# How the GpSimd queue waits before the accumulate DMA that forms the hidden-row remainder

A Trainium2 kernel in raw Bass, reviewed for correctness before it was run.

## The reference

~~~python
import numpy as np
import jax
import jax.numpy as jnp
def _softmax(x, axis=-1):
    return jax.nn.softmax(x, axis=axis)
def _gelu(x):
    return jax.nn.gelu(x, approximate=True)
def _silu(x):
    return jax.nn.silu(x)
def _sigmoid(x):
    return jax.nn.sigmoid(x)
def _layernorm(x, axis=-1, eps=1e-05):
    m = jnp.mean(x, axis=axis, keepdims=True)
    v = jnp.var(x, axis=axis, keepdims=True)
    return (x - m) / jnp.sqrt(v + eps)
def _scatter_add(tgt, idx, src, axis=0):
    return tgt.at[idx].add(src)
def _segment_sum(src, seg, n):
    return jax.ops.segment_sum(src, seg, n)
kernel_name = 'mk_xattn_ffn_d1_seqx_r4_d18965'
def setup_inputs(seed: int=0):
    np.random.seed(seed)
    _w = jnp.asarray
    def _rec_inputs():
        import jax
        import jax.numpy as jnp
        _rk = jax.random.key(seed)
        x = 7.22e-05 + 1 * jax.random.normal(jax.random.fold_in(_rk, 1), (4, 512, 512), jnp.float32)
        _lenS = 512 - jax.random.randint(jax.random.fold_in(_rk, 7), (4,), 0, max(1, 512 // 4) + 1, jnp.int32)
        _lenS2 = 512 - jax.random.randint(jax.random.fold_in(_rk, 8), (4,), 0, max(1, 512 // 4) + 1, jnp.int32)
        _ctx_1024P = jax.random.normal(jax.random.fold_in(_rk, 11), (4, 16, 256), jnp.float32)
        _ctx_1024c = jax.random.dirichlet(jax.random.fold_in(_rk, 511), 0.3 * jnp.ones((16,), jnp.float32), (4, 512))
        _ctx_1024t = jnp.einsum('bsk,bkd->bsd', _ctx_1024c, _ctx_1024P)
        _ctx_1024t = _ctx_1024t * jax.lax.rsqrt(jnp.mean(jnp.square(_ctx_1024t)) + 1e-12) * 0.953939
        ctx_1024 = 2.81802e-05 + 1.00001 * (_ctx_1024t + 0.3 * jax.random.normal(jax.random.fold_in(_rk, 611), (4, 512, 256), jnp.float32))
        return (x, ctx_1024)
    x, ctx_1024 = _rec_inputs()
    def _L0_xattn_setup():
        import jax, jax.numpy as jnp
        import numpy as np
        key = jax.random.key(seed)
        ks = jax.random.split(key, 6)
        B, L, N, C, D = (8, 128, 512, 256, 128)
        return {'teacher_logits': jax.random.normal(ks[0], (B, L, N), dtype=jnp.float32), 'teacher_features': jax.random.normal(ks[1], (B, N, C), dtype=jnp.float32), 'Wq': jax.random.normal(ks[2], (D, C), dtype=jnp.float32) * (1.0 / np.sqrt(C)), 'bq': jnp.zeros((D,), dtype=jnp.float32), 'Wk': jax.random.normal(ks[3], (D, C), dtype=jnp.float32) * (1.0 / np.sqrt(C)), 'bk': jnp.zeros((D,), dtype=jnp.float32)}
    _L0_xattn_all = _L0_xattn_setup()
    _L0_xattn_in = {k: v for k, v in _L0_xattn_all.items() if k in ('Wq', 'bq', 'Wk', 'bk')}
    del _L0_xattn_all
    def _L0_ffn_setup():
        import jax, jax.numpy as jnp
        import numpy as np
        _FP8_MAX = 448.0
        _BLOCK = 32
        _EPS = 1e-30
        def _mx_dequant(t):
            rows, feat = t.shape
            blocks = t.reshape(rows, feat // _BLOCK, _BLOCK)
            max_abs = jnp.max(jnp.abs(blocks), axis=-1)
            scales = jnp.maximum(max_abs / _FP8_MAX, _EPS)
            q = (blocks / scales[..., None]).astype(jnp.float8_e4m3fn).astype(jnp.float32)
            return (q * scales[..., None]).reshape(rows, feat)
        def _mx_linear(x2d, w):
            return _mx_dequant(x2d) @ _mx_dequant(w).T
        key = jax.random.key(seed)
        k1, k2, k3, k4 = jax.random.split(key, 4)
        B, S, H, I = (2, 256, 512, 2048)
        return {'x': jax.random.normal(k1, (B, S, H), dtype=jnp.float32), 'gate_w': jax.random.normal(k2, (I, H), dtype=jnp.float32) * 0.02, 'up_w': jax.random.normal(k3, (I, H), dtype=jnp.float32) * 0.02, 'down_w': jax.random.normal(k4, (H, I), dtype=jnp.float32) * 0.02}
    _L0_ffn_all = _L0_ffn_setup()
    _L0_ffn_in = {k: v for k, v in _L0_ffn_all.items() if k in ('gate_w', 'up_w', 'down_w')}
    del _L0_ffn_all
    return {'x': x, 'ctx_1024': ctx_1024, 'L0_xattn_Wq': _L0_xattn_in['Wq'], 'L0_xattn_bq': _L0_xattn_in['bq'], 'L0_xattn_Wk': _L0_xattn_in['Wk'], 'L0_xattn_bk': _L0_xattn_in['bk'], 'L0_ffn_gate_w': _L0_ffn_in['gate_w'], 'L0_ffn_up_w': _L0_ffn_in['up_w'], 'L0_ffn_down_w': _L0_ffn_in['down_w']}
def reference(x, ctx_1024, L0_xattn_Wq, L0_xattn_bq, L0_xattn_Wk, L0_xattn_bk, L0_ffn_gate_w, L0_ffn_up_w, L0_ffn_down_w):
    import jax
    import jax.numpy as jnp
    def _L0_xattn_ref(teacher_logits, teacher_features, Wq, bq, Wk, bk):
        import jax, jax.numpy as jnp
        import numpy as np
        query = jnp.einsum('bnc,dc->bnd', teacher_features, Wq) + bq
        key = jnp.einsum('bnc,dc->bnd', teacher_features, Wk) + bk
        energy = jnp.einsum('bnd,bmd->bnm', query, key)
        attention = jax.nn.softmax(energy, axis=-1)
        x_m = jnp.einsum('bln,bmn->blm', teacher_logits, attention)
        return x_m
    def _L0_ffn_ref(x, gate_w, up_w, down_w):
        import jax, jax.numpy as jnp
        import numpy as np
        _FP8_MAX = 448.0
        _BLOCK = 32
        _EPS = 1e-30
        def _mx_dequant(t):
            rows, feat = t.shape
            blocks = t.reshape(rows, feat // _BLOCK, _BLOCK)
            max_abs = jnp.max(jnp.abs(blocks), axis=-1)
            scales = jnp.maximum(max_abs / _FP8_MAX, _EPS)
            q = (blocks / scales[..., None]).astype(jnp.float8_e4m3fn).astype(jnp.float32)
            return (q * scales[..., None]).reshape(rows, feat)
        def _mx_linear(x2d, w):
            return _mx_dequant(x2d) @ _mx_dequant(w).T
        B, S, H = x.shape
        x2d = x.reshape(B * S, H)
        gate = _mx_linear(x2d, gate_w)
        up = _mx_linear(x2d, up_w)
        h = jax.nn.silu(gate) * up
        out = _mx_linear(h, down_w)
        return out.reshape(B, S, H)
    x = x + _L0_xattn_ref(_layernorm(x, axis=-1), ctx_1024, L0_xattn_Wq, L0_xattn_bq, L0_xattn_Wk, L0_xattn_bk)
    x = x + _L0_ffn_ref(_layernorm(x, axis=-1), L0_ffn_gate_w, L0_ffn_up_w, L0_ffn_down_w)
    return x
_drawn_inputs = setup_inputs
def setup_inputs(seed=0):
    import zlib
    import numpy as np
    out = dict(_drawn_inputs(seed))
    spreads = {'L0_xattn_bq': (0.0, 0.1), 'L0_xattn_bk': (0.0, 0.1)}
    factors = {}
    for name, (base, spread) in spreads.items():
        noise = np.random.default_rng([zlib.crc32(name.encode()), seed]).standard_normal(out[name].shape)
        drawn = base * np.exp(spread * noise) if base else spread * noise
        out[name] = jnp.asarray(drawn.astype(out[name].dtype))
    for name, factor in factors.items():
        out[name] = (out[name] * factor).astype(out[name].dtype)
    return out
~~~

## The kernel before

This version passed the check below.

Parts that the change does not touch are left out, as marked.

~~~python
from contextlib import ExitStack, contextmanager
import concourse.bass as bass
from concourse import mybir
F32 = mybir.dt.float32
BF16 = mybir.dt.bfloat16
F16 = mybir.dt.float16
I32 = mybir.dt.int32
ALU = mybir.AluOpType
ACT = mybir.ActivationFunctionType
AX = mybir.AxisListType
P = 128
BLOCK = 32
FP8_MAX = 448.0
TINY = 1e-30
LN_EPS = 1e-5
MAGIC = float(2 ** 20)
MAGIC_FLOOR = 1.5 * 2 ** 14
EXPONENT_BITS = 0x7F800000
X_SCALE = float(2 ** 10)
ROOM = 64.0
TURN_STEPS = 20
SLOT_STEPS = 15
def xattn_ffn(nc, x, ctxT, wqT, bq, wkT, bk, gate_w, up_w, down_w, ident, out):
    B, L, H = x.shape
    C = ctxT.shape[1]
    I = gate_w.shape[0]
    LT = L // P
    HT = H // P
    CT = C // P
    IT = I // P
    CH = I // 512
    RT = B * LT
    UNIT = 2048
    GROUPS = UNIT // 512
    RING = LT
# ... lines 36 to 42 left out
    x1_dram = nc.dram_tensor("x1_dram", (RT, P, H), F32, kind="Internal").ap()
    with ExitStack() as stack:
        def sb(name, shape, dt):
            return stack.enter_context(nc.sbuf_tensor(name, shape, dt))
        def bank(name):
            return stack.enter_context(nc.psum_tensor(name, [P, 512], F32))
        def sem(name):
            return stack.enter_context(nc.semaphore(name))
# ... lines 51 to 54 left out
        X = sb("X", [P, LT, H], F32)
        h = sb("h", [P, RING, UNIT], F32)
        W = [sb(f"W{k}", [P, UNIT], F32) for k in range(3)]
        absW = sb("absW", [P, UNIT], BF16)
        AT = sb("AT", [P, HT, 512], F32)
# ... lines 60 to 70 left out
        NB = UNIT // BLOCK
# ... lines 72 to 95 left out
        XB = H // BLOCK
# ... lines 97 to 104 left out
        XT = R1
# ... lines 106 to 116 left out
        G = [bank(f"G{i}") for i in range(4)]
        TB = [bank(f"TB{i}") for i in range(2)]
        AB = [bank(f"AB{i}") for i in range(2)]
# ... lines 120 to 141 left out
        xm_taken = sem("xm_taken")
        rows0_ready = sem("rows0_ready")
        rows0_v = sem("rows0_v")
        rows0_abs = sem("rows0_abs")
        rows0_d = sem("rows0_d")
        smax_ready = sem("smax_ready")
        umax_ready = sem("umax_ready")
        wv_ready = sem("wv_ready")
        wabs_ready = sem("wabs_ready")
        wabs_used = sem("wabs_used")
        wd_ready = sem("wd_ready")
        turned = sem("turned")
        hi_ready = sem("hi_ready")
        rest_ready = sem("rest_ready")
        lo_ready = sem("lo_ready")
        xs_ready = sem("xs_ready")
        xr_ready = sem("xr_ready")
        xnorm_ready = sem("xnorm_ready")
        xv_ready = sem("xv_ready")
        xabs_ready = sem("xabs_ready")
        xd_ready = sem("xd_ready")
        xhi_ready = sem("xhi_ready")
        xlo_ready = sem("xlo_ready")
        gate_ready = sem("gate_ready")
        unscale_ready = sem("unscale_ready")
        up_ready = sem("up_ready")
        silu_ready = sem("silu_ready")
        h_ready = sem("h_ready")
        hv_ready = sem("hv_ready")
        habs_ready = sem("habs_ready")
        hd_ready = sem("hd_ready")
        hhi_ready = sem("hhi_ready")
        hrest_in = sem("hrest_in")
        hlo_ready = sem("hlo_ready")
        down_ready = sem("down_ready")
        down_taken = sem("down_taken")
        class Steps:
            def __init__(self, s):
                self.s, self.base, self.n, self.turn, self.each = s, 0, 0, 0, 0
            def done(self, instruction):
                instruction.then_inc(self.s, 1)
                self.n += 1
            @property
            def value(self):
                return self.turn * self.each + (self.base + self.n)
            def enter(self, turn, each):
                self.base, self.n, self.turn, self.each = self.base + self.n, 0, turn, each
            def leave(self, turns):
                assert self.n == self.each, (self.n, self.each)
                self.base, self.n, self.turn, self.each = self.base + turns * self.each, 0, 0, 0
        ROWS0 = 2
        def unit(b, k):
            return (0, 1, 3)[k] if isinstance(b, int) and b == 0 else 3 * b + (k + 1)
        UNITS = 3 * B + 1
        def rows0_half(half):
            return (rows0[:, half * UNIT // 2:(half + 1) * UNIT // 2], slice(half * NB // 2, (half + 1) * NB // 2))
        def group(u, g):
            return g % 2, 4 * u + g
        TAIL = RT - RING
        def unit_part(gu, dn, k, g, b):
            if k < 2:
                return gu[:, g, k, b, :]
            return dn[:, 4 * g:4 * g + 4, bass.ds(b * P, P)]
        FIRST, LAST = RING, RT - 1
        def run_slots(slot, fori):
            slot(FIRST, result=False)
            with fori(FIRST + 1, LAST) as r:
                slot(r)
            slot(LAST, last=True)
        def hidden_rows(j):
            return W[(0, 1, 2, 0)[j - TAIL] if isinstance(j, int) and j >= TAIL else 1][:, :]
        hidden_parts = W[2][:, :].bitcast(F16).rearrange("p (a n) -> p a n", a=2)
        def tail_unit(j):
            return UNITS + j - TAIL
        def down_bank(j):
            return AB[(j - TAIL + 1) % 2 if isinstance(j, int) and j >= TAIL else 0]
        def odown_of(j):
            return odown[:, j - TAIL + 1 if isinstance(j, int) and j >= TAIL else 0, :]
        block = stack.enter_context(nc.Block())
        @block.sync
        def _(sp):
            def load_unit(b, k):
                rows = (gate_rows, up_rows, down_rows)[k]
                dst = W[k][:, :] if k == 2 else W[k][:, :].rearrange("p (t n) -> p t n", n=H)
                sp.dma_start(dst, rows[b]).then_inc(w_in[k], 16)
            def store_rows(b):
                sp.wait_ge(xm_taken, LT * b + LT)
                rows = x1_dram[bass.ds(b * LT, LT)].rearrange("t p h -> p t h")
                sp.dma_start(rows, X[:, :, :]).then_inc(x1_written, 16)
            def loads(b):
                sp.wait_ge(turned, group(unit(b - 1, 0), 4)[1])
                load_unit(b, 0)
                sp.wait_ge(xm_ready, LT * b)
                sp.dma_start(ctx_sb[:, :, :], ctx_cols[b]).then_inc(ctx_in, 16)
                store_rows(b - 1)
                sp.wait_ge(x1_written, 16 * b)
                if isinstance(b, int):
                    sp.wait_ge(rows0_ready, LT)
                sp.dma_start(X[:, :, :], x_rows[b]).then_inc(x_in, 16)
                sp.wait_ge(turned, group(unit(b - 1, 1), 4)[1])
                load_unit(b, 1)
                sp.wait_ge(turned, group(unit(b - 1, 2), 4)[1])
                load_unit(b, 2)
            sp.dma_start(ctx_sb[:, :, :], ctx_cols[0]).then_inc(ctx_in, 16)
            load_unit(0, 0)
            for dst, src in ((wq_sb[:, :, :], wqT.rearrange("(t p) d -> p t d", p=P)),
                             (wk_sb[:, :, :], wkT.rearrange("(t p) d -> p t d", p=P)),
                             (bq_sb[:, :], bq), (bk_sb[:, :], bk), (idf[:, :], ident)):
                sp.dma_start(dst, src).then_inc(consts_in, 16)
            sp.dma_start(X[:, :, :], x_rows[0]).then_inc(x_in, 16)
            load_unit(0, 1)
            load_unit(0, 2)
            loads(1)
            with sp.Fori(2, B) as b:
                loads(b)
            sp.wait_ge(turned, group(unit(B - 1, 0), 4)[1])
            sp.dma_start(row_in, x1_dram[FIRST]).then_inc(row_loaded, 16)
            store_rows(B - 1)
            sp.wait_ge(x1_written, 16 * B)
            def turn_row():
                sp.dma_start_transpose(xr[:, :, :].rearrange("p a (t n) -> p (a t) n", n=P),
                                       x_parts.rearrange("p a n -> p (a n)")).then_inc(xr_in, 16)
            def load_row(r):
                sp.dma_start(row_in, x1_dram[r]).then_inc(row_loaded, 16)
            def load_residual(j):
                sp.dma_start(row_out, x1_dram[j]).then_inc(residual_loaded, 16)
            def turn_hidden():
                for part in range(2):
                    sp.dma_start_transpose(hT[:, part, :, :], hidden_parts[:, part, :]).then_inc(hT_in, 16)
            def store_out(j):
                sp.wait_ge(down_taken, j + 1)
                sp.dma_start(out_rows[j], row_out).then_inc(out_written, 16)
            def slot(r):
                if not isinstance(r, int) or r > FIRST:
                    store_out(r - (RING + 1))
                sp.wait_ge(hlo_ready, r - (RING - 1))
                if not isinstance(r, int) or r > FIRST:
                    sp.wait_ge(out_written, 16 * r - 16 * RING)
                load_residual(r - RING)
                turn_hidden()
                if not isinstance(r, int) or r < LAST:
                    sp.wait_ge(xlo_ready, r - (FIRST - 2))
                    sp.wait_ge(up_ready, 4 * r + 4)
                    if not isinstance(r, int) or r < LAST - 1:
                        load_row(r + 2)
                    turn_row()
            sp.wait_ge(xlo_ready, 1)
            load_row(FIRST + 1)
            turn_row()
            slot(FIRST)
            with sp.Fori(FIRST + 1, LAST - 1) as r:
                slot(r)
            slot(LAST - 1)
            slot(LAST)
            for j in range(TAIL - 1, RT):
                store_out(j)
                sp.wait_ge(out_written, 16 * (j + 1))
                if j + 1 < RT:
                    load_residual(j + 1)
        @block.gpsimd
        def _(pool):
            own = Steps(pool_step)
            def carry_wait(n):
                nc.gpsimd.tensor_tensor(pool_idle[:, n:n + 1], mhalf[:, 0:1], mhalf[:, 0:1], ALU.mult)
            def inverse_std(m, n, ready):
                own.done(nc.gpsimd.tensor_scalar(veps[:, 0:n], m[:, :, 1], LN_EPS, 1.0, ALU.add, ALU.mult))
                own.done(nc.gpsimd.tensor_scalar(nmean[:, 0:n], m[:, :, 0], -1.0, 0.0, ALU.mult, ALU.add))
                pool.wait_ge(pool_step, own.value)
                own.done(nc.gpsimd.tensor_tensor(rstd[:, 0:n], veps[:, 0:n], mhalf[:, 0:n], ALU.pow))
                pool.wait_ge(pool_step, own.value)
                nc.gpsimd.tensor_tensor(nmr[:, 0:n], nmean[:, 0:n], rstd[:, 0:n], ALU.mult).then_inc(ready, 1)
            def unit_max(b, k):
                pool.wait_ge(smax_ready, 3 * b + (k + 1))
                carry_wait(1 + k)
                nc.gpsimd.partition_all_reduce(umax[:, k:k + 1], smax[:, k:k + 1], P,
                                               bass.bass_isa.ReduceOp.max).then_inc(umax_ready, 1)
            own.done(nc.gpsimd.memset(mhalf[:, :], -0.5))
            pool.wait_ge(pool_step, own.value)
            unit_max(0, 0)
            pool.wait_ge(stats_ready, 1)
            inverse_std(mv, LT, rstd_ready)
            unit_max(0, 1)
            pool.wait_ge(stats_ready, 2)
            inverse_std(mv, LT, rstd_ready)
            unit_max(0, 2)
            with pool.Fori(1, B) as b:
                own.enter(b - 1, 3)
                unit_max(b, 0)
                pool.wait_ge(stats_ready, b + 2)
                carry_wait(0)
                inverse_std(mv, LT, rstd_ready)
                unit_max(b, 1)
                unit_max(b, 2)
                own.leave(B - 1)
            def row_std(n):
                pool.wait_ge(xs_ready, n + 1)
                carry_wait(0)
                inverse_std(xmv[:, :].unsqueeze(1), 1, xr_ready)
            def hidden_rest(j):
                pool.wait_ge(hhi_ready, j + 1)
                nc.gpsimd.dma_start(hidden_rows(j), hidden_parts[:, 0, :],
                                    accum_op=ALU.add).then_inc(hrest_in, 16)
            row_std(0)
            with pool.Fori(1, RT - FIRST) as n:
                own.enter(n - 1, 3)
                row_std(n)
                hidden_rest(n - 1)
                own.leave(RT - FIRST - 1)
            hidden_rest(TAIL - 1)
        @block.tensor
        def _(pe):
            def turn4(dst, tiles):
                for j, t in enumerate(tiles):
                    last = pe.matmul(dst[:, j * P:(j + 1) * P], t, idf[:, :], is_transpose=True,
                                     start=(j == 0), stop=(j == 3))
                return last
            def turn_group(u, g, tiles):
                which, n = group(u, g)
                if not isinstance(n, int) or n >= 2:
                    pe.wait_ge(lo_ready, n - 1)
                turn4(TB[which], tiles).then_inc(turned, 1)
            def subtract_hi(u, g, hi):
                which, n = group(u, g)
                pe.wait_ge(hi_ready, n + 1)
                pe.matmul(TB[which][:, :], neg_id[:, :], hi, start=False, stop=True,
                          skip_group_check=True).then_inc(rest_ready, 1)
            def half_products(pair, g, xhi, xlo, chunk):
                dst = G[2 * pair + g]
                m = 0
                for j in range(HT):
                    for a, w in ((xhi, gu_hi), (xhi, gu_lo), (xlo, gu_hi)):
                        last = pe.matmul(dst[:, :], a[:, j * P:(j + 1) * P], w[:, j, g, chunk, :],
                                         start=(m == 0), stop=(m == 3 * HT - 1))
                        m += 1
                last.then_inc((gate_ready, up_ready)[g], 1)
            def turn_unit(b, k):
                u = unit(b, k)
                pe.wait_ge(wd_ready, 3 * b + (k + 1))
                for pair in range(GROUPS // 2):
                    for g in (2 * pair, 2 * pair + 1):
                        if k < 2:
                            tiles = [W[k][:, t * H + g * P:t * H + (g + 1) * P] for t in range(4)]
                        else:
                            tiles = [W[k][:, (4 * g + t) * P:(4 * g + t + 1) * P] for t in range(4)]
                        turn_group(u, g, tiles)
                    yield
                    for g in (2 * pair, 2 * pair + 1):
                        subtract_hi(u, g, unit_part(gu_hi, dn_hi, k, g, b))
                    yield
            def turn(b, attention=True, products=True):
                taken = 14 * b
                nothing = iter(())
                def half(r, g):
                    if products:
                        if r == 0 and g == 0:
                            pe.wait_ge(lo_ready, group(3 * b - 1, 4)[1])
                        if g == 0:
                            pe.wait_ge(h_ready, LT * b + (r - LT + 1))
                        half_products(r % 2, g, xT_hi[:, r, :], xT_lo[:, r, :], b - 1)
                def attend(step, *args):
                    if attention:
                        step(*args)
                def project(i):
                    w = (wq_sb, wk_sb)[i]
                    pe.wait_ge(ctx_in, 16 * b + 16)
                    if not isinstance(b, int):
                        pe.wait_ge(xm_taken, LT * b + (i - 1))
                    for t in range(CT):
                        last = pe.matmul(AB[i][:, :], w[:, t, :], ctx_sb[:, t, :], start=(t == 0), stop=(t == CT - 1))
                    last.then_inc(att_ready, 1)
                def energies(nt):
                    pe.wait_ge(att_taken, taken + max(nt + 1, 2))
                    pe.matmul(AB[nt % 2][:, :], qT[:, nt * P:(nt + 1) * P], kT,
                              start=True, stop=True).then_inc(energy_ready, 1)
                def turn_probs(nt):
                    pe.wait_ge(att_taken, taken + (nt + 7))
                    pe.wait_ge(probs_ready, LT * b + (nt + 1))
                    turn4(AB[nt % 2], [probs[:, nt, j * P:(j + 1) * P] for j in range(HT)]).then_inc(att_ready, 1)
                def turn_rows(lt):
                    if lt < 2:
                        pe.wait_ge(att_taken, taken + (lt + 5))
                    else:
                        pe.wait_ge(xm_taken, LT * b + (lt - 1))
                    pe.wait_ge(xn_ready, LT * b + (lt + 1))
                    turn4(AB[lt % 2], [xn[:, lt % 2, j * P:(j + 1) * P] for j in range(HT)]).then_inc(att_ready, 1)
                def attend_rows(lt, tiles=range(HT)):
                    if tiles[0] == 0:
                        pe.wait_ge(att_taken, taken + max(lt + 11, 12))
                    for j in tiles:
                        last = pe.matmul(AB[lt % 2][:, :], XT[:, lt % 2, j * P:(j + 1) * P], AT[:, j, :],
                                         start=(j == 0), stop=(j == HT - 1))
                    if tiles[-1] == HT - 1:
                        last.then_inc(xm_ready, 1)
                down = turn_unit(b - 1, 2) if products else nothing
                gate, up = (turn_unit(b, 0), turn_unit(b, 1)) if attention else (nothing, nothing)
                half(0, 0)
                attend(project, 0)
                attend(project, 1)
                half(0, 1)
                attend(energies, 0)
                attend(energies, 1)
                half(1, 0)
                next(down, None)
                half(1, 1)
                next(down, None)
                attend(energies, 2)
                attend(energies, 3)
                half(2, 0)
                next(down, None)
                attend(turn_rows, 0)
                attend(turn_rows, 1)
                next(down, None)
                half(2, 1)
                attend(turn_probs, 0)
                attend(turn_probs, 1)
                if products:
                    next(gate, None)
                attend(turn_probs, 2)
                attend(turn_probs, 3)
                if products:
                    next(gate, None)
                attend(attend_rows, 0)
                next(gate, None)
                attend(attend_rows, 1)
                next(gate, None)
                attend(turn_rows, 2)
                attend(turn_rows, 3)
                if not products:
                    next(gate)
                half(3, 0)
                if products:
                    next(up, None)
                attend(attend_rows, 2)
                if products:
                    next(up, None)
                attend(attend_rows, 3, range(HT // 2))
                if products:
                    next(up, None)
                attend(attend_rows, 3, range(HT // 2, HT))
                if products:
                    next(up, None)
                half(3, 1)
                for part in (gate, up):
                    for _ in part:
                        pass
            pe.wait_ge(consts_in, 80)
            pe.wait_ge(const_ready, 1)
            turn(0, products=False)
            for pair in range(2):
                pe.wait_ge(rows0_d, pair + 1)
                for t in (2 * pair, 2 * pair + 1):
                    turn_group(ROWS0, t, [rows0[:, t * H + j * P:t * H + (j + 1) * P] for j in range(HT)])
                for t in (2 * pair, 2 * pair + 1):
                    subtract_hi(ROWS0, t, xT_hi[:, t, :])
            with pe.Fori(1, B) as b:
                turn(b)
            turn(B, attention=False)
            def down_pass(j, g, passes):
                for k in range(4 * g, 4 * g + 4):
                    for a, w in passes:
                        last = pe.matmul(down_bank(j)[:, :], hT[:, a, k, :], (dn_hi, dn_lo)[w][:, k, :],
                                         start=(k == 0 and a == 0 and w == 0), stop=(k == IT - 1 and a == 1))
                if g == 3 and (1, 0) in passes:
                    last.then_inc(down_ready, 1)
            def slot(r, result=True, last=False):
                j = r - RING
                def products(c):
                    pe.wait_ge(h_ready, 4 * r + (c + 1))
                    half_products(c % 2, 0, xr[:, 0, :], xr[:, 1, :], c)
                    half_products(c % 2, 1, xr[:, 0, :], xr[:, 1, :], c)
                pe.wait_ge(xr_in, 16 * r - 16 * (FIRST - 1))
                for c in range(4):
                    products(c)
                pe.wait_ge(hT_in, 32 * j + 32)
                if result:
                    pe.wait_ge(down_taken, j)
                for g in range(GROUPS):
                    down_pass(j, g, ((0, 0), (0, 1), (1, 0)))
            run_slots(slot, pe.Fori)
            groups = [(j, g) for j in range(TAIL, RT) for g in range(GROUPS)]
            def hi_of(g):
                return hT[:, 0, 4 * g:4 * g + 4, :]
            def turn_next(j, g):
                if g == 0:
                    pe.wait_ge(hd_ready, j + 1)
                hw = hidden_rows(j)
                turn_group(tail_unit(j), g, [hw[:, (4 * g + t) * P:(4 * g + t + 1) * P] for t in range(4)])
            for n, (j, g) in enumerate(groups):
                if n == 0:
                    turn_next(j, g)
                    subtract_hi(tail_unit(j), g, hi_of(g))
                if g == 0 and j > TAIL:
                    pe.wait_ge(down_taken, j - 1)
                down_pass(j, g, ((0, 0), (0, 1)))
                if n + 1 < len(groups):
                    turn_next(*groups[n + 1])
                pe.wait_ge(lo_ready, group(tail_unit(j), g)[1] + 1)
                down_pass(j, g, ((1, 0),))
                if n + 1 < len(groups):
                    following = groups[n + 1]
                    subtract_hi(tail_unit(following[0]), following[1], hi_of(following[1]))
# ... lines 543 to 731 left out
        def _(dve):
            own = Steps(dve_step)
            def carry_wait():
                dve.tensor_copy(dve_idle[:, :], bq_sb[:, :])
            def then(instruction):
# ... lines 737 to 756 left out
            def row_stats(n):
# ... lines 758 to 760 left out
                if not isinstance(n, int):
                    carry_wait()
                for lt in range(LT):
                    last = dve.bn_aggr(mv[:, lt, :], stats[:, lt, :])
# ... lines 765 to 797 left out
            def keep_unscale(b):
                dve.wait_ge(h_ready, LT * b + 2)
                if not isinstance(b, int):
                    carry_wait()
                dve.tensor_copy(now_unscale[:, :], unscale[:, 0:2, bass.ds(b, 1)]).then_inc(unscale_ready, 1)
                dve.wait_ge(unscale_ready, b + 1)
# ... lines 804 to 916 left out
            def stats_of_row(r):
                dve.wait_ge(row_loaded, 16 * (r - (FIRST - 1)))
                then(dve.bn_stats(xstats[:, :], row_in))
                if not isinstance(r, int):
                    carry_wait()
                dve.bn_aggr(xmv[:, :], xstats[:, :]).then_inc(xs_ready, 1)
            def scale_row(r):
# ... lines 924 to 1016 left out
def kernel(x, ctx_1024, L0_xattn_Wq, L0_xattn_bq, L0_xattn_Wk, L0_xattn_bk, L0_ffn_gate_w, L0_ffn_up_w, L0_ffn_down_w):
# ... lines 1018 to 1033 left out
    args = [nc.dram_tensor(f"in_{n}", a.shape, mybir.dt.from_np(a.dtype), kind="ExternalInput").ap()
            for n, a in arrays.items()]
    out = nc.dram_tensor("out_y", arrays["x"].shape, F32, kind="ExternalOutput").ap()
# ... lines 1037 to 1040 left out
~~~

## The change

In the row phase, GpSimd starts an accumulating DMA that adds the fp16 high part of a hidden row onto the fp32 row, leaving the remainder for the low part. The change puts the small idle multiply already used elsewhere on this queue between the `hhi_ready` wait and that DMA. A plain elementwise instruction then carries the loop-valued wait, and the DMA follows it in queue order. The idle multiply writes a scratch column separate from the one `row_std` uses.

~~~diff
--- before.py
+++ after.py
@@ -338,8 +338,9 @@
                 carry_wait(0)
                 inverse_std(xmv[:, :].unsqueeze(1), 1, xr_ready)
             def hidden_rest(j):
                 pool.wait_ge(hhi_ready, j + 1)
+                carry_wait(1)
                 nc.gpsimd.dma_start(hidden_rows(j), hidden_parts[:, 0, :],
                                     accum_op=ALU.add).then_inc(hrest_in, 16)
             row_std(0)
             with pool.Fori(1, RT - FIRST) as n:
~~~

## The check

The check is the build for the chip, then a run in the instruction-level simulator with its race detector on. The run must end, and the outputs must be finite and agree with the reference within bounds. The ways it can end:

A. it passes
B. a data race: two accesses to the same memory (SBUF, PSUM or DRAM) that nothing orders, a PSUM bank conflict among them
C. a semaphore race: a wait that different increments can meet, or an increment or clear that is not ordered with a wait and can change what the wait sees
D. deadlock or hang: instructions wait on each other for ever, whether the build finds the cycle, the simulator stops, or the run times out
E. NaN or inf turns up in an output or on the way
F. wrong values: finite, but they differ from the reference by more than the check allows
G. a read of memory that was never written or still holds another tile's data, or an access out of bounds
H. the build refuses the kernel: no space, an operand or instruction that the hardware rules do not allow, or a check of the builder such as low-precision accumulation
I. the chip stops the program with an error

## The review, before the run

**What the new line does.** `carry_wait(1)` issues `tensor_tensor(pool_idle[:, 1:2], mhalf[:, 0:1], mhalf[:, 0:1], ALU.mult)`. It has no semaphore increment. Nothing reads `pool_idle`, so the values cannot change.

**Checked and found safe.**
- Bounds: `unit_max` already uses columns 1 to 3 through `carry_wait(1 + k)`, so column 1 exists.
- Uninitialised read: `mhalf` is set by the first memset, followed by `pool.wait_ge(pool_step, own.value)`.
- Step counts: the new instruction does not go through `own.done`, so `own.enter(n - 1, 3)` still matches the three counted steps of `row_std`.
- Deadlock: the `hhi_ready` threshold is still `j + 1`, and the program order of waits on GpSimd is unchanged. `hrest_in` still gains 16 per row.
- Build: the same multiply after a register-valued wait already builds in `row_std` and `unit_max`.
- PSUM: not touched. The operands are SBUF, which GpSimd may use.

**DMA ordering.** The DMA reads `hidden_parts[:, 0, :]` and updates `hidden_rows(j)`. Before the change, it directly followed `pool.wait_ge(hhi_ready, j + 1)`. Now a multiply stands between them. If the wait blocks the queue, the DMA is still gated. If the wait rides on the multiply, the DMA depends on queue order behind an engine instruction. `partition_all_reduce` already relies on this, but no DMA on this queue did before.

**Reuse of column 1.** The numbers are B=4, LT=4, RT=16, RING=FIRST=4 and TAIL=12. Column 1 is written by:
1. `unit_max(b, 0)`. Its last write is in the batch loop at b=3. `row_std(0)` comes before any new write, and its `pool_step` waits cover increments issued after that write. This is ordered.
2. `hidden_rest(n - 1)` for n = 1..11. Between trips, the next `row_std(n)` waits on `pool_step` increments from instructions issued after the earlier multiply. This is ordered.
3. `hidden_rest(TAIL - 1)`, row 11, after the loop. The preceding column 1 write is trip n=11, row 10. Between the two stand only the row-10 DMA and `pool.wait_ge(hhi_ready, 12)`. There is no `row_std` and no `pool_step` wait.

**Can another path order that last pair?** After the trip-11 multiply, no GpSimd compute instruction increments any semaphore. `xr_ready` for that trip comes from `row_std`, before the multiply.

The one later signal is the DMA's `hrest_in`. The high part of row 11 overwrites the buffer that DMA reads, so its writer presumably waits for `hrest_in`, and `hhi_ready` 12 follows. That chain proves the DMA finished. It proves the multiply finished only if issuing a DMA implies that earlier GpSimd compute has completed. The Trainium skill's page on PSUM warns that the sequencer waits for dispatch of earlier instructions, not their completion.

**How the existing code treats this hazard.** The column argument of `carry_wait` looks built for it. `unit_max(b, 1)` and `unit_max(b, 2)` run without a self-wait between them and use columns 2 and 3. Every earlier reuse of a column has an `inverse_std`, with its `pool_step` waits, in between. The tail call is the first reuse without one.

**Against a failure.** Both writes use the same engine, partitions, cores and bytes, and store the same value. A detector that accepts in-order writes from one engine, or that orders a GpSimd DMA behind earlier GpSimd work, would stay silent.

**Least trusted place.** The final `hidden_rest(TAIL - 1)` deserves the least trust, because its `pool_idle[:, 1:2]` write follows trip 11's with no completion wait. The DMA's ordering behind the carrier comes second.

Chances: A 0.42, B 0.50, C 0.02, D 0.02, E 0.005, F 0.01, G 0.01, H 0.01, I 0.005.

Forecast: B

## The result

The version failed with a data race.

~~~text
RaceCondition: Single-core race (core 0)
WRITE(pool_idle) without proper synchronization with prior op WRITE(pool_idle) which is Pool instruction #158, but this WRITE is only synchronized with Pool instructions through #157.
Prior Instruction I-337 :  PL TensorTensor wait:S[hhi_ready]>=R[Pool_Pool___fori_313_i_snap_316] out=[dt.float32@pool_idle_set+1:[[4, 128], [1, 1]]] in=[dt.float32@mhalf_set:[[4, 128], [1, 1]], dt.float32@mhalf_set:[[4, 128], [1, 1]]] op=AluOpType.mult 
Current Instruction I-342 :  PL TensorTensor wait:S[hhi_ready]>=12 out=[dt.float32@pool_idle_set+1:[[4, 128], [1, 1]]] in=[dt.float32@mhalf_set:[[4, 128], [1, 1]], dt.float32@mhalf_set:[[4, 128], [1, 1]]] op=AluOpType.mult 
~~~

## The repair

A later version passed the same check. Against the failing version:

~~~diff
--- before.py
+++ after.py
@@ -333,19 +333,20 @@
                 unit_max(b, 1)
                 unit_max(b, 2)
                 own.leave(B - 1)
             def row_std(n):
                 pool.wait_ge(xs_ready, n + 1)
                 carry_wait(0)
                 inverse_std(xmv[:, :].unsqueeze(1), 1, xr_ready)
             def hidden_rest(j):
                 pool.wait_ge(hhi_ready, j + 1)
-                carry_wait(1)
+                if not isinstance(j, int):
+                    carry_wait(1)
                 nc.gpsimd.dma_start(hidden_rows(j), hidden_parts[:, 0, :],
                                     accum_op=ALU.add).then_inc(hrest_in, 16)
             row_std(0)
             with pool.Fori(1, RT - FIRST) as n:
                 own.enter(n - 1, 3)
                 row_std(n)
                 hidden_rest(n - 1)
                 own.leave(RT - FIRST - 1)
             hidden_rest(TAIL - 1)
~~~

## Why

The fault is that `hidden_rest` writes the same scratch column on every call, and between its last two calls stands no wait that proves the first one's multiply has finished.

`carry_wait(1)` expands to `nc.gpsimd.tensor_tensor(pool_idle[:, n:n + 1], mhalf[:, 0:1], mhalf[:, 0:1], ALU.mult)` with n = 1. It carries no semaphore increment. Both instructions in the message are this multiply. Each writes `pool_idle_set+1`, each reads `mhalf_set` twice, and each has a wait on `hhi_ready` attached.

The current instruction waits for `>=12`. With RT = 16, RING = LT = 4 and TAIL = 12, that is `hidden_rest(TAIL - 1)`, where j + 1 = 12. The prior instruction waits on a loop register, so it belongs to the call `hidden_rest(n - 1)`. That loop runs n from 1 to 11.

Between one trip's multiply and the next stands `row_std(n)`. Its `inverse_std` waits on `pool_step` for increments from instructions issued after the earlier multiply. So the column 1 writes of trips 1 to 11 are ordered among themselves, and trip 11's is the one left open.

After trip 11's multiply, GpSimd issues only the accumulate DMA and then the tail call. The last GpSimd compute instruction before that multiply is the `nmr` product, which increments `xr_ready`. No later GpSimd compute instruction signals anything. The message fits: the prior write is Pool instruction #158, and the current one is "only synchronized with Pool instructions through #157". By program order #157 is most likely that `nmr` product.

The repair puts `if not isinstance(j, int):` in front of `carry_wait(1)`. Inside the Fori, j is `n - 1`, which is not an int, so the multiply stays. In the tail call j is the int 11, so the multiply is not emitted. The second write of the reported pair is gone.

This cures the fault, since no pair of unordered column 1 writes remains. The tail DMA again directly follows `pool.wait_ge(hhi_ready, j + 1)` with a constant threshold, as in the version before the change, which passed. The repair contains nothing else.

The passing run of the repaired version also answers the other doubt. In the loop the wait rides on the multiply and the DMA follows in queue order, and the check accepts that.

The evidence does not settle which semaphore chain synchronizes the tail multiply through #157, because the producers of `hhi_ready` are among the lines left out. It also does not show whether `hhi_ready` 12 depends on `hrest_in`. If it does, the message implies that the detector does not take the DMA's completion as proof that the multiply before it has finished.

## On a chip

Probably only the checker objects to this pair: both multiplies store 0.25 in the same bytes, and no printed line reads `pool_idle`. The Trainium skill's GPSIMD page says that each core serves its own 16 partitions and moves to the next instruction after finishing its share, so the same core writes each byte both times. No chip run is shown.

## The review in hindsight

The review named the exact pair and chose the right letter. The deciding step was to list every writer of column 1 and ask what stood between each two. It found that at the tail "There is no `row_std` and no `pool_step` wait." It then looked for a substitute signal and observed that "no GpSimd compute instruction increments any semaphore" after the last trip's multiply, which is the gap that the message reports between #158 and #157.

It kept A close behind, on the chance that a detector "accepts in-order writes from one engine". The code gave hints against that: `inverse_std` waits on `pool_step` between its own dependent instructions, and `unit_max` takes a different column for each k.

One statement goes a little further than the evidence. "Nothing reads `pool_idle`" holds for the printed lines, but parts of the kernel are left out. The forecast did not depend on it.

## What to carry to other kernels

When an instruction is added only to carry a wait, treat its scratch output as a real buffer: list every write to it and find the completion wait or an explicit drain between each two, even on one engine (here GpSimd) and with equal values. Check the seam between a loop and the call peeled off after it, where the waits of the loop's other calls no longer stand between two uses. A wait attached to the second instruction orders it only behind what that semaphore's chain covers, and for an instruction without an increment, look for a later compute instruction on its engine that has one.
